# A change to a kernel

A Trainium2 kernel in raw Bass. Each change is traced through the code before it is run; then its result is given, and at the end why.

## The inputs

From the reference program:

~~~python
kernel_name = 'mk_xattn_ffn_d2_seqx_r4_2a03cb'
~~~

The reference program's inputs, by name, type and shape:

~~~text
x: float32 [4, 512, 512]
ctx_2048: float32 [4, 1024, 512]
mask_BxS2_bk0: bool [4, 1024]
L0_xattn_decay: float32 []
L0_xattn_W_in: float32 [512, 512]
L0_xattn_b_in: float32 [512]
L0_xattn_W_out: float32 [512, 512]
L0_xattn_b_out: float32 [512]
L0_xattn_gamma: float32 [512]
L0_xattn_beta: float32 [512]
L0_ffn_SU_ug: float32 [512]
L0_ffn_SU_dp: float32 [2048]
L0_ffn_Wscale_ug: float32 [4096]
L0_ffn_Wscale_dp: float32 [512]
L0_ffn_W_up: float32 [2048, 512]
L0_ffn_W_gate: float32 [2048, 512]
L0_ffn_W_down: float32 [512, 2048]
L1_ffn_gate_kernel: float32 [512, 32]
L1_ffn_gate_proj: float32 [32, 512, 192]
L1_ffn_up_proj: float32 [32, 512, 192]
L1_ffn_down_proj: float32 [32, 192, 512]
~~~

## The kernel

This version passes the check below. Parts that the changes do not touch are left out, as marked.

~~~python
from contextlib import ExitStack
import numpy as np
import concourse.bass as bass
from concourse import mybir
F32 = mybir.dt.float32
F16 = mybir.dt.float16
U8 = mybir.dt.uint8
I32 = mybir.dt.int32
ALU = mybir.AluOpType
ACT = mybir.ActivationFunctionType
AXX = mybir.AxisListType.X
P = 128
B, S, D, T2 = 4, 512, 512, 1024
KC = D // P
TT = S // P
NT = B * TT
INTER = 2048
FC = INTER // P
NE, M, TOPK = 32, 192, 8
ML = M - P
GU = 2 * M
EW = KC * GU + 2 * D
EH = EW // 2
# ... lines 24 to 26 left out
NTILE = NTOK * TOPK // P + NE
TABLE = NTILE + 8
LIST = NTOK // P
TW = D + NE
U = 8
# ... lines 32 to 36 left out
EPS = 1e-5
W_S = 256.0
U_S = 32.0
H_S = 64.0
# ... lines 41 to 43 left out
C_BIN, C_SUG, C_SDP, C_WU, C_WG, C_DEC = 0, KC, 2 * KC, 2 * KC + FC, 2 * KC + 2 * FC, 2 * KC + 3 * FC
NCOL = C_DEC + 1
def wait(eng, sem, value):
    if isinstance(value, int) and value <= 0:
        return
    eng.wait_ge(sem, value)
def wait_apart(eng, sem, value, passed):
    eng.wait_ge(sem, value)
    eng.sem_inc(passed, 1)
def build(nc, a_x, a_ctxT, a_ctx, a_mask, a_winT, a_woutT, a_cols, a_rows, a_wupT, a_wgateT, a_wdT,
          a_gk, a_exp, a_ident, a_had, a_tri, d_exp, d_list, d_tok, a_out):
    ctx = ExitStack()
    with ctx:
        def sb(name, shape, dt):
            return ctx.enter_context(nc.sbuf_tensor(name, shape, dt))
        def sem(name):
            return ctx.enter_context(nc.semaphore(name))
        X = sb("X", [P, NT * D], F32)
        HT = sb("HT", [P, 8192], F32)
        Z = sb("Z", [P, TT, D], F32)
        SUMM = sb("SUMM", [P, B, D], F32)
        ROWS = sb("ROWS", [P, 4, D], F32)
        COLS = sb("COLS", [P, NCOL], F32)
        BIG = sb("BIG", [P, 24576], F32)
        EX = sb("EX", [P, 3072], F32)
        ident = sb("ident", [P, P], F32)
# ... lines 70 to 79 stand in the diff
        cm = sb("cm", [P, KC, B], F32)
        sT = sb("sT", [P, KC, B], F32)
        valid = sb("valid", [P, B], F32)
        attn = sb("attn", [P, 2, 6], F32)
        nw = sb("nw", [P, 4, TT], F32)
        gk = sb("gk", [P, KC, NE], F32)
        gkh = sb("gkh", [P, KC, NE], F16)
        gkl = sb("gkl", [P, KC, NE], F16)
        tri = sb("tri", [P, 4, P], F16)
# ... lines 89 to 91 left out
        SELS = sb("SELS", [P, NE], F16)
# ... lines 93 to 100 left out
        PS = ctx.enter_context(nc.psum_tensor("PS", [P, 8, 512], F32))
        def f16(t, start, shape):
            n = int(np.prod(shape)) // 2
            v = t[:, start:start + n].bitcast(F16)
            if len(shape) == 2:
                return v.rearrange("p (a b) -> p a b", a=shape[0])
            return v
        def f32(t, start, shape):
            v = t[:, start:start + int(np.prod(shape))]
            if len(shape) == 2:
                return v.rearrange("p (a b) -> p a b", a=shape[0])
            return v
        cxT = [f32(BIG, i * 4096, (KC, T2)) for i in range(2)]
        winT = f32(BIG, 8192, (KC, D))
        woutT = f32(BIG, 10240, (KC, D))
        vrow = BIG[:, 12288:12288 + T2]
# ... lines 117 to 124 stand in the diff
        wh = f16(BIG, 0, (KC, 2 * INTER))
# ... lines 126 to 135 stand in the diff
        al = [f16(EX, 2560 + i * 256, (512,)) for i in range(2)]
        qh = f16(HT, 0, (KC, 2 * S))
        ql = f16(HT, 2048, (KC, 2 * S))
        cTst = f32(HT, 4096, (KC, T2))
        cTh = [f16(BIG, i * 8192, (KC, T2)) for i in range(2)]
        cTl = [f16(BIG, i * 8192 + 2048, (KC, T2)) for i in range(2)]
        cNh = [f16(BIG, i * 8192 + 4096, (KEYC, D)) for i in range(2)]
        cNl = [f16(BIG, i * 8192 + 6144, (KEYC, D)) for i in range(2)]
# ... lines 144 to 150 left out
        spare_rows = BIG[:, 15360:15360 + NE * LIST].bitcast(I32)
# ... lines 152 to 179 left out
        TCMP = ex(TABLE // 2, F16)
        CE = ex(1)
        CI = ex(2, I32)
        CH = ex(1, F16)
        TWK = ex(4 * TABLE, p=1).rearrange("p (a t) -> p a t", a=4)
        TAB = ex(5 * TABLE, I32, p=1).rearrange("p (a t) -> p a t", a=5)
        TCUM = ex(NE, I32, p=1)
# ... lines 187 to 207 stand in the diff
        s_g, s_u, s_silu, s_a, s_ah, s_al, s_dn, s_x2 = (sem(n) for n in (
            "gate_product", "up_product", "silu_ready", "hidden_ready", "hidden_hi", "hidden_lo",
            "down_used_hidden", "ffn_added"))
        s_passed, s_ppassed, s_spassed = sem("wait_passed"), sem("pool_wait_passed"), sem("sync_wait_passed")
        s_bias, s_val = sem("bias_ready"), sem("valid_ready")
        s_cth, s_ctl, s_cnh, s_cnl = (sem(n) for n in ("keys_hi", "keys_lo", "values_hi", "values_lo"))
        s_sc, s_s, s_mx, s_nm, s_p, s_pt, s_pth, s_ptl, s_rc, s_rv, s_rd, s_xr = (sem(n) for n in (
# ... lines 215 to 217 left out
        s_gkh, s_gkl, s_rc0 = sem("router_hi"), sem("router_lo"), sem("router_consts")
# ... lines 219 to 225 left out
        s_lst, s_zst, s_gst, s_res, s_zr, s_spare, s_idx = (sem(n) for n in (
            "lists_cleared", "tokens_stored", "routing_weights_stored", "residual_stored", "zero_row_ready",
            "spare_rows_cleared", "lists_landed"))
        s_tp, s_tq, s_tab = sem("table_product"), sem("table_step"), sem("tables_ready")
        s_wl = sem("expert_landed")
        s_gi = sem("tile_rows_ready")
        s_xg = [sem(f"tile_gathered{i}") for i in range(U)]
        s_add = [sem(f"tile_added{i}") for i in range(V)]
        s_xt, s_xh, s_xl, s_ug, s_es, s_ea, s_at, s_ah2, s_al2, s_ed, s_y = (sem(n) for n in (
# ... lines 235 to 250 stand in the diff
                sp.dma_start(cxT[b % 2], a_ctxT[b].rearrange("(k p) t -> p k t", p=P)).then_inc(s_cx[b % 2], 16)
# ... lines 252 to 259 stand in the diff
            for c in range(8):
                if c >= 2:
                    sp.wait_ge(s_wul, c - 1)
                src = (up, gate)[c % 2]
                sp.dma_start(wst[c % 2], src[:, :, (c // 2) * 512:(c // 2 + 1) * 512]).then_inc(s_ws[c % 2], 16)
            def load_half(e, h):
                src = a_exp[bass.ds(e, 1), :, h * EH:(h + 1) * EH].rearrange("a p w -> p (a w)")
                sp.dma_start(est[h], src).then_inc(s_est[h], 16)
            def store_half(e, h):
                dst = d_exp[bass.ds(e, 1), :, :].rearrange("a p w -> p (a w)")
# ... lines 270 to 275 stand in the diff
            with sp.Fori(0, NE - 1) as e:
                for h in range(2):
# ... lines 278 to 316 left out
            def load_expert(e, h):
                src = d_exp[bass.ds(e, 1), :, :].rearrange("a p w -> p (a w)")
# ... lines 319 to 329 left out
            with sp.Fori(1, NE // 2) as i:
                for h in range(2):
                    wait_apart(sp, s_wl, i * 32 + 16 * h, s_spassed)
                    done = sp.value_load(TCUM[0:1, bass.ds(i * 2 + (h - 2), 1)], min_val=1, max_val=NTILE + 1)
                    sp.wait_ge(s_ed, done)
                    load_expert(i * 2 + h, h)
            for w in range(V):
# ... lines 337 to 344 stand in the diff
                      allow_small_or_imprecise_dtypes=True).then_inc(s_rc0, 1)
            pool.memset(SELS[:, :], 0.0).then_inc(s_ss, 1)
# ... lines 347 to 374 stand in the diff
                    wait_apart(pool, s_pos, it * 2 + (j + 1), s_ppassed)
                    for t in range(TT):
                        for c in range(TOPK):
                            pool.indirect_dma_start(d_list, bass.IndirectOffsetOnAxis(ap=POS[:, j, t, c:c + 1], axis=0),
# ... lines 379 to 403 left out
            def add(t, u):
                first = pool.value_load(TAB[0:1, 4, bass.ds(t, 1)], min_val=0, max_val=NTILE - 1)
# ... lines 406 to 412 left out
            for u in range(U):
                gather(u + AHEAD, (u + AHEAD) % U, 1 if u + AHEAD >= U else None)
                add(u, u)
            with pool.Fori(1, NTILE // U) as it:
                for u in range(U):
                    t = it * U + u
                    gather(t + AHEAD, (u + AHEAD) % U, it * (U // V) + (u + AHEAD - U) // V + 1)
# ... lines 420 to 475 stand in the diff
            def values_hi(b, p):
                act.wait_ge(s_cN, b * 16 + 16)
                act.activation(cNh[p], cNst, ACT.Copy, scale=C_S).then_inc(s_cnh, 1)
            def exp_tile(t, l):
                act.wait_ge(s_nm, t + 1)
                if l:
                    act.wait_ge(s_pt, t)
# ... lines 483 to 489 stand in the diff
            act.wait_ge(s_gk, 16)
            act.activation(gkh[:, :, :], gk[:, :, :], ACT.Copy, scale=E_S).then_inc(s_gkh, 1)
            act.wait_ge(s_x2, NT)
            with act.Fori(0, B // 2) as it:
# ... lines 494 to 530 left out
            with act.Fori(0, NTILE // U) as it:
# ... lines 532 to 536 left out
                    tile_silu(t + 1, (u + 1) % 2)
        @block.vector
# ... lines 539 to 545 stand in the diff
            dve.wait_ge(s_pre, 3)
            v.tensor_scalar(SG[:, 0, :], SG[:, 0, :], U_S, None, ALU.mult).then_inc(s_pre, 1)
            dve.wait_ge(s_dec, 1)
            v.tensor_tensor_scan(vrow, sm[:, 0:1].to_broadcast([P, T2]), ones, 0.0, ALU.mult, ALU.add)\
                .then_inc(s_pre, 1)
            dve.wait_ge(s_pre, 5)
            v.reduce_sum(sm[:, 1:2], vrow, AXX).then_inc(s_pre, 1)
            dve.wait_ge(s_pre, 6)
            v.tensor_scalar(sm[:, 2:2 + KC], COLS[:, C_BIN:C_BIN + KC], sm[:, 1:2], 1.0 / T2, ALU.mult, ALU.mult)\
                .then_inc(s_pre, 1)
            for b in range(B):
                dve.wait_ge(s_cx[b % 2], 16 * (b // 2 + 1))
                for k in range(KC):
                    if b or k:
                        dve.wait_ge(s_ttr, b * KC + k)
                    v.tensor_tensor_reduce(out=junk, in0=cxT[b % 2][:, k, :], in1=vrow[:, ::-1], scale=1.0, scalar=0.0,
                                           op0=ALU.mult, op1=ALU.add, accum_out=cm[:, k, b:b + 1]).then_inc(s_ttr, 1)
            dve.wait_ge(s_st, 1)
            dve.wait_ge(s_pre, 7)
# ... lines 565 to 594 stand in the diff
                for t in range(TT):
# ... lines 596 to 604 stand in the diff
                v.tensor_scalar(var, mv[:, :, 1], EPS, None, ALU.add).then_inc(s_nw, 1)
                dve.wait_ge(s_nw, steps + 1)
                v.tensor_scalar(work.bitcast(I32), var.bitcast(I32), 1, None, ALU.logical_shift_right).then_inc(s_nw, 1)
                dve.wait_ge(s_nw, steps + 2)
                v.tensor_scalar(y.bitcast(I32), work.bitcast(I32), -1, MAGIC, ALU.mult, ALU.add).then_inc(s_nw, 1)
                v.tensor_scalar(half, var, -0.5, None, ALU.mult).then_inc(s_nw, 1)
                for i in range((NEWTON - 4) // 3):
                    dve.wait_ge(s_nw, steps + (4 + 3 * i))
                    v.tensor_tensor(work, y, half, ALU.mult).then_inc(s_nw, 1)
                    dve.wait_ge(s_nw, steps + (5 + 3 * i))
                    v.tensor_tensor(work, work, y, ALU.mult).then_inc(s_nw, 1)
                    dve.wait_ge(s_nw, steps + (6 + 3 * i))
                    v.scalar_tensor_tensor(y, work, 1.5, y, ALU.add, ALU.mult).then_inc(s_nw, 1)
                dve.wait_ge(s_nw, steps + NEWTON)
            def normalise(q, tile, rstd):
                wait(dve, s_tr, q * 4)
# ... lines 621 to 668 stand in the diff
                if h == 0:
                    v.scalar_tensor_tensor(eol, est[0], E_S, eoh, ALU.mult, ALU.subtract).then_inc(s_el, 1)
                else:
                    nl = EL - EH
                    v.scalar_tensor_tensor(eol[:, 0:nl], est[1][:, 0:nl], E_S, eoh[:, 0:nl], ALU.mult, ALU.subtract)\
                        .then_inc(s_el2, 1)
# ... lines 675 to 703 stand in the diff
            v.reduce_max(valid[:, :], mask.rearrange("p (b t) -> p b t", b=B), AXX).then_inc(s_val, 1)
# ... lines 705 to 707 left out
            dve.wait_ge(s_x2, NT)
            def keys_lo(b, p):
                dve.wait_ge(s_cth, b + 1)
                v.scalar_tensor_tensor(cTl[p], cTst, C_S, cTh[p], ALU.mult, ALU.subtract).then_inc(s_ctl, 1)
# ... lines 712 to 726 left out
            def readout_add(t, l, b):
# ... lines 728 to 731 left out
                v.tensor_tensor(attn[:, p, 4:5], attn[:, p, 3:4], valid[:, bass.ds(b, 1)], ALU.mult).then_inc(s_rv, 1)
                dve.wait_ge(s_rv, t + 1)
                dve.wait_ge(s_rd, t + 1)
                v.scalar_tensor_tensor(xt(t), PS[:, 6, :], attn[:, p, 4:5], xt(t), ALU.mult, ALU.add).then_inc(s_xr, 1)
            def round_lo(q, k, hi, lo, bank):
                dve.wait_ge(s_thi, q * 4 + (4 * B + k + 1))
# ... lines 738 to 744 stand in the diff
                v.tensor_scalar(RT[:, 0, :, :], PS[:, 7, 0:TT * NE].rearrange("p (t e) -> p t e", e=NE),
                                1.0 / (H_S * E_S), None, ALU.mult).then_inc(s_L, 1)
                wait_apart(dve, s_L, b + 1, s_passed)
                for t in range(TT):
                    v.max(M8[:, t, :], RT[:, 0, t, :]).then_inc(s_m8, 1)
                wait_apart(dve, s_m8, b * TT + TT, s_passed)
# ... lines 751 to 891 left out
        def _(pe):
            mm = nc.tensor.matmul
            pe.wait_ge(s_wio, 32)
            pe.wait_ge(s_ttr, B * KC)
            for ec in range(KC):
                for k in range(KC):
                    last = mm(PS[:, 0, ec * B:(ec + 1) * B], winT[:, k, ec * P:(ec + 1) * P], cm[:, k, :],
                              start=(k == 0), stop=(k == KC - 1))
            last.then_inc(s_st, 1)
            pe.wait_ge(s_sTb, 1)
            for b in range(B):
                wait(pe, s_summ, b - 1)
# ... lines 904 to 936 stand in the diff
                return mm(out, ll, rh, start=False, stop=last_group)
            def cols(t, k, at):
# ... lines 939 to 978 stand in the diff
                    pe.wait_ge(s_s, t - 1)
# ... lines 980 to 982 left out
                for n in range(2):
                    for k in range(KC):
                        last = three(PS[:, 2 * p + n, :], qh[:, k, l * P:(l + 1) * P], ql[:, k, l * P:(l + 1) * P],
# ... lines 986 to 988 left out
            def router_chunk(q, k, bank, copied):
                pe.wait_ge(s_tlo, copied)
                for t in range(TT):
                    last = nc.tensor.transpose(PS[:, bank, t * P:(t + 1) * P], Z[:, t, k * P:(k + 1) * P], ident[:, :])
                last.then_inc(s_tr, 1)
            def logits(q):
                pe.wait_ge(s_tlo, q * 4 + (4 * B + KC))
                for t in range(TT):
                    for k in range(KC):
                        ts = slice(t * P, (t + 1) * P)
                        last = three(PS[:, 7, t * NE:(t + 1) * NE], rh[:, k, ts], rl[:, k, ts], gkh[:, k, :], gkl[:, k, :],
                                     k == 0, k == KC - 1)
                last.then_inc(s_lg, 1)
            def rank(b):
                pe.wait_ge(s_sel, b + 1)
                pe.wait_ge(s_ss, b + 1)
                for t in range(TT):
# ... lines 1006 to 1009 left out
                    last = mm(out, tri[:, 2, :], SELS[:, :], start=False, stop=True)
                last.then_inc(s_rkp, 1)
            pe.wait_ge(s_gkl, 1)
            with pe.Fori(0, B // 2) as it:
# ... lines 1014 to 1019 left out
                for l in range(8):
# ... lines 1021 to 1028 left out
                    for c in range(KEYC):
                        last = nc.tensor.transpose(PS[:, 4 + c // 4, (c % 4) * P:(c % 4 + 1) * P], pr[:, c * P:(c + 1) * P], ident[:, :])
# ... lines 1031 to 1119 left out
    cols = asc(np.concatenate([column(L0_xattn_b_in), column(L0_ffn_SU_ug), column(L0_ffn_SU_dp),
                               column(ws[:INTER]), column(ws[INTER:]),
                               np.broadcast_to(np.reshape(np.asarray(L0_xattn_decay), (1, 1)), (P, 1))], axis=1))
    rows = asc(np.broadcast_to(np.stack([np.asarray(L0_xattn_gamma), np.asarray(L0_xattn_beta),
                                         np.asarray(L0_xattn_b_out), np.asarray(L0_ffn_Wscale_dp)])[None], (P, 4, D)))
    gate, up, down = (np.asarray(a) for a in (L1_ffn_gate_proj, L1_ffn_up_proj, L1_ffn_down_proj))
# ... lines 1126 to 1131 left out
    before = np.triu(np.ones((P, P)))
# ... lines 1133 to 1160 left out
~~~

## The check

Each version is built for the chip and then run in the instruction-level simulator with its race detector on. The run must end, and the outputs must be finite and agree with the reference within bounds. A version can fail by a data race, a semaphore race, a deadlock, NaN or inf, wrong values, a read of memory that it has not written, or a refusal by the build. The simulator fills memory that was never written with NaN and refuses most reads of bytes that still belong to an earlier tile.

## Change 1, to the kernel above

~~~diff
--- before.py
+++ after.py
@@ -70,10 +70,6 @@
         had = sb("had", [P, 2, P], F16)
         st = sb("st", [P, TT, 6], F32)
         mv = sb("mv", [P, TT, 2], F32)
-        ve = sb("ve", [P, TT], F32)
-        rs = sb("rs", [P, TT], F32)
-        epsc = sb("epsc", [P, TT], F32)
-        mhalf = sb("mhalf", [P, TT], F32)
         sm = sb("sm", [P, 16], F32)
         SG = sb("SG", [P, 2, FC], F32)
         SDPC = sb("SDPC", [P, FC], F32)
@@ -117,8 +113,8 @@
         ones = BIG[:, 13312:13312 + T2]
         junk = BIG[:, 14336:14336 + T2]
         sTb = Z[:, :, :].rearrange("p a b -> p (a b)").rearrange("p (i m) -> p i m", m=P)
-        WA = f32(HT, 0, (FC, P))
-        WB = f32(HT, 2048, (FC, P))
+        WA = [f32(X, TT * D, (FC, P)), f32(X, 2 * TT * D, (FC, P)), f32(HT, 2048, (FC, P))]
+        WB = f32(X, 3 * TT * D, (FC, P))
         Sh = f16(EX, 0, (FC, P))
         Sl = f16(EX, 1024, (FC, P))
         wst = [f32(HT, 4096 + i * 2048, (KC, 512)) for i in range(2)]
@@ -126,10 +122,14 @@
         wl = f16(BIG, 8192, (KC, 2 * INTER))
         w2h = f16(BIG, 16384, (FC, D))
         w2l = f16(BIG, 20480, (FC, D))
-        hh = f16(HT, 0, (KC, S))
-        hl = f16(HT, 1024, (KC, S))
-        uh = f16(HT, 2048, (KC, S))
-        ul = f16(HT, 3072, (KC, S))
+        hid = f16(HT, 0, (2 * 2 * KC * S,))
+        def had_hi(b, k):
+            return hid[:, bass.ds((b % 2) * (2 * KC * S) + k * S, S)]
+        def had_lo(b, k):
+            return hid[:, bass.ds((b % 2) * (2 * KC * S) + (KC + k) * S, S)]
+        Z16 = Z[:, :, :].bitcast(F16)
+        uh = [Z16[:, :, k * 2 * P:k * 2 * P + P] for k in range(KC)]
+        ul = [Z16[:, :, k * 2 * P + P:(k + 1) * 2 * P] for k in range(KC)]
         gs = [EX[:, i * 512:(i + 1) * 512] for i in range(2)]
         af = [EX[:, 1024 + i * 512:1536 + i * 512] for i in range(2)]
         ah = [f16(EX, 2048 + i * 256, (512,)) for i in range(2)]
@@ -187,21 +187,21 @@
         GIX = ex(U, I32)
         def xt(tile):
             return X[:, bass.ds(tile * D, D)]
-        s_const, s_wio, s_x, s_gk, s_mask, s_out = (sem(n) for n in (
-            "const_landed", "mixer_weights_landed", "x_landed", "router_landed", "mask_landed", "out_landed"))
+        s_const, s_rows, s_wio, s_x, s_gk, s_mask, s_out = (sem(n) for n in (
+            "const_landed", "rows_landed", "mixer_weights_landed", "x_landed", "router_landed", "mask_landed", "out_landed"))
         s_cx = [sem(f"mixer_context_landed{i}") for i in range(2)]
         s_ws = [sem(f"ffn_weights_landed{i}") for i in range(2)]
-        s_wd = sem("down_slice_landed")
+        s_wd = [sem(f"down_slice_landed{i}") for i in range(3)]
         s_cT, s_cN = sem("keys_landed"), sem("values_landed")
         s_est = [sem(f"expert_half_landed{i}") for i in range(2)]
         s_eh, s_el, s_el2, s_eo = sem("expert_half_hi"), sem("expert_half_lo"), sem("expert_rows_lo"), sem("expert_half_stored")
-        s_setup, s_dec, s_pre = sem("pool_consts_set"), sem("decay_gate_ready"), sem("mixer_step")
+        s_dec, s_pre = sem("decay_gate_ready"), sem("mixer_step")
         s_ttr, s_st, s_sT, s_sTb, s_smp, s_summ = (sem(n) for n in (
             "context_summed", "states_product", "states_ready", "states_spread", "summary_product", "summary_ready"))
-        s_fly, s_sh, s_sl, s_w2p, s_w2f, s_w2h, s_w2l = (sem(n) for n in (
-            "butterfly_done", "down_split_hi", "down_split_lo", "down_product", "down_scaled", "down_hi", "down_lo"))
+        s_fly, s_wsc, s_sh, s_sl, s_w2p, s_w2h, s_w2l = (sem(n) for n in (
+            "butterfly_done", "down_scaled", "down_split_hi", "down_split_lo", "down_product", "down_hi", "down_lo"))
         s_wuh, s_wul = sem("ffn_weights_hi"), sem("ffn_weights_lo")
-        s_bn, s_mv, s_ve, s_rs = (sem(n) for n in ("ln_stats", "ln_moments", "ln_var_eps", "ln_rstd"))
+        s_bn, s_mv = sem("ln_stats"), sem("ln_moments")
         s_z, s_h = sem("mixer_ln_step"), sem("normalised")
         s_tr, s_thi, s_tlo, s_hd = (sem(n) for n in (
             "transposed", "transposed_hi", "transposed_lo", "hadamard_done"))
@@ -235,16 +235,9 @@
             "tile_transposed", "tile_hi", "tile_lo", "tile_gate_up", "tile_silu", "tile_hidden", "hidden_transposed",
             "hidden_t_hi", "hidden_t_lo", "tile_down", "tile_weighted"))
         block = ctx.enter_context(nc.Block())
-        NCONST = 5
         @block.sync
         def _(sp):
             sp.dma_start(COLS[:, :], a_cols).then_inc(s_const, 16)
-            sp.dma_start(ROWS[:, :, :], a_rows).then_inc(s_const, 16)
-            sp.dma_start(ident[:, :], a_ident).then_inc(s_const, 16)
-            sp.dma_start(had[:, :, :], a_had).then_inc(s_const, 16)
-            sp.dma_start(tri[:, :, :], a_tri).then_inc(s_const, 16)
-            sp.wait_ge(s_rc0, 1)
-            sp.dma_start(d_list.rearrange("(p c) a -> p (c a)", p=P), spare_rows).then_inc(s_lst, 16)
             for b in range(B):
                 if b >= 2:
                     sp.wait_ge(s_ttr, (b - 1) * KC)
@@ -252,8 +245,16 @@
                 if b == 1:
                     sp.dma_start(winT, a_winT.rearrange("(k p) e -> p k e", p=P)).then_inc(s_wio, 16)
                     sp.dma_start(woutT, a_woutT.rearrange("(k p) e -> p k e", p=P)).then_inc(s_wio, 16)
-            sp.dma_start(X[:, :].rearrange("p (t d) -> p t d", d=D),
-                         a_x.rearrange("(t p) d -> p t d", p=P)).then_inc(s_x, 16)
+                    sp.dma_start(ROWS[:, :, :], a_rows).then_inc(s_rows, 16)
+                    sp.dma_start(ident[:, :], a_ident).then_inc(s_rows, 16)
+                    sp.dma_start(had[:, :, :], a_had).then_inc(s_rows, 16)
+                    sp.dma_start(tri[:, :, :], a_tri).then_inc(s_rows, 16)
+            def load_x(first, last):
+                sp.dma_start(X[:, first * D:last * D].rearrange("p (t d) -> p t d", d=D),
+                             a_x[first * P:last * P, :].rearrange("(t p) d -> p t d", p=P)).then_inc(s_x, 16)
+            load_x(0, TT)
+            sp.wait_ge(s_rc0, 1)
+            sp.dma_start(d_list.rearrange("(p c) a -> p (c a)", p=P), spare_rows).then_inc(s_lst, 16)
             sp.dma_start(gk[:, :, :], a_gk.rearrange("(k p) e -> p k e", p=P)).then_inc(s_gk, 16)
             up = a_wupT.rearrange("(k p) f -> p k f", p=P)
             gate = a_wgateT.rearrange("(k p) f -> p k f", p=P)
@@ -270,6 +271,8 @@
                 nl = (EH, EL - EH)[h]
                 sp.dma_start(dst[:, h * EH:(h + 1) * EH], eoh).then_inc(s_eo, 16)
                 sp.dma_start(dst[:, EW + h * EH:EW + h * EH + nl], eol[:, 0:nl]).then_inc(s_eo, 16)
+            sp.wait_ge(s_w2l, 4 * FC)
+            load_x(TT, NT)
             sp.wait_ge(s_wul, 8)
             for h in range(2):
                 load_half(0, h)
@@ -337,8 +340,6 @@
                 sp.wait_ge(s_add[w], 16 + 16 * (NTILE // V))
         @block.gpsimd
         def _(pool):
-            pool.memset(epsc[:, :], EPS).then_inc(s_setup, 1)
-            pool.memset(mhalf[:, :], -0.5).then_inc(s_setup, 1)
             pool.iota(spare_rows, pattern=[[0, NE * LIST]], base=NTOK, channel_multiplier=1).then_inc(s_rc0, 1)
             pool.iota(IDS[:, :], pattern=[[P, NT]], base=0, channel_multiplier=1).then_inc(s_rc0, 1)
             pool.iota(EOFF[:, :, :], pattern=[[0, TT], [LIST, NE]], base=1, channel_multiplier=0,
@@ -347,28 +348,25 @@
             pool.sem_inc(s_idu, 1)
             pool.sem_inc(s_eo, 1)
             pool.sem_inc(s_ed, 1)
+            def load_slice(s):
+                pool.dma_start(WA[s % 3], a_wdT[:, s * P:(s + 1) * P].rearrange("(c p) d -> p c d", p=P))\
+                    .then_inc(s_wd[s % 3], 16)
+            for s in range(3):
+                load_slice(s)
             for s in range(4):
-                if s:
-                    pool.wait_ge(s_sl, s)
-                pool.dma_start(WA, a_wdT[:, s * P:(s + 1) * P].rearrange("(c p) d -> p c d", p=P)).then_inc(s_wd, 16)
-                pool.wait_ge(s_wd, 16 * (s + 1))
-                if s:
-                    pool.wait_ge(s_w2l, s)
-                src, dst = WA, WB
-                for n, h in enumerate((1, 2, 4, 8)):
+                pool.wait_ge(s_wd[s % 3], 16 * (s // 3 + 1))
+                src, dst = WA[s % 3], WB
+                for n, h in enumerate((1, 2)):
                     i = src.rearrange("p (g t h) d -> p g t (h d)", t=2, h=h)
                     q = dst.rearrange("p (g t h) d -> p g t (h d)", t=2, h=h)
-                    if n:
-                        pool.wait_ge(s_fly, 8 * s + 2 * n)
+                    if s or n:
+                        pool.wait_ge(s_fly, 4 * s + 2 * n)
                     pool.tensor_tensor(q[:, :, 0, :], i[:, :, 0, :], i[:, :, 1, :], ALU.add).then_inc(s_fly, 1)
                     pool.tensor_tensor(q[:, :, 1, :], i[:, :, 0, :], i[:, :, 1, :], ALU.subtract).then_inc(s_fly, 1)
                     src, dst = dst, src
-            pool.wait_ge(s_setup, 2)
-            with pool.Fori(0, 3 * B) as n:
-                pool.wait_ge(s_mv, n * TT + TT)
-                pool.tensor_tensor(ve[:, :], mv[:, :, 1], epsc[:, :], ALU.add).then_inc(s_ve, 1)
-                pool.wait_ge(s_ve, n + 1)
-                pool.tensor_tensor(rs[:, :], ve[:, :], mhalf[:, :], ALU.pow).then_inc(s_rs, 1)
+                if s == 1:
+                    pool.wait_ge(s_sl, 1)
+                    load_slice(3)
             pool.wait_ge(s_lst, 16)
             with pool.Fori(0, B // 2) as it:
                 for j in range(2):
@@ -420,56 +418,73 @@
                     add(t, u)
         @block.scalar
         def _(act):
-            act.wait_ge(s_const, 16 * NCONST)
-            act.wait_ge(s_lst, 16)
+            act.wait_ge(s_const, 16)
             act.activation(sm[:, 0:1], COLS[:, C_DEC:C_DEC + 1], ACT.Sigmoid).then_inc(s_dec, 1)
-            for s in range(4):
-                act.wait_ge(s_fly, 8 * (s + 1))
-                if s:
-                    act.wait_ge(s_w2p, 4 * s)
-                act.activation(Sh, WA, ACT.Copy, scale=W_S).then_inc(s_sh, 1)
-                act.wait_ge(s_w2f, FC * (s + 1))
-                act.activation(w2h[:, :, s * P:(s + 1) * P], WB, ACT.Copy).then_inc(s_w2h, 1)
-            act.wait_ge(s_summ, B)
-            for c in range(8):
-                act.wait_ge(s_ws[c % 2], 16 * (c // 2 + 1))
-                o = (c % 2) * INTER + (c // 2) * 512
-                act.activation(wh[:, :, o:o + 512], wst[c % 2], ACT.Copy, scale=W_S).then_inc(s_wuh, 1)
-            def transposed_hi(q, e, dst, bank, scale, sem_in):
-                act.wait_ge(sem_in, q)
-                act.activation(dst, PS[:, bank, :], ACT.Copy, scale=scale).then_inc(s_thi, 1)
-            def ffn_prep(b):
-                for k in range(KC):
-                    transposed_hi(b * 4 + (k + 1), None, uh[:, k, :], 4 + k % 2, COLS[:, C_SUG + k:C_SUG + k + 1], s_tr)
-                for j in range(KC):
-                    transposed_hi(b * 4 + (j + 1), None, hh[:, j, :], 4 + j % 2, 1.0, s_hd)
-            def ffn_chunk(F, f, p, first):
+            def fold_split_hi(s):
+                act.wait_ge(s_wsc, s + 1)
+                wait(act, s_w2p, 4 * s)
+                act.activation(Sh, WA[s % 3], ACT.Copy, scale=W_S).then_inc(s_sh, 1)
+            def fold_hi(s):
+                for c in range(FC):
+                    act.wait_ge(s_w2p, 4 * s + c // 4 + 1)
+                    act.activation(w2h[:, c, s * P:(s + 1) * P], PS[:, 4 + c // 4, (c % 4) * P:(c % 4 + 1) * P], ACT.Copy,
+                                   scale=SDPC[:, c:c + 1]).then_inc(s_w2h, 1)
+            def ffn_weights_hi(first, last):
+                for c in range(first, last):
+                    act.wait_ge(s_ws[c % 2], 16 * (c // 2 + 1))
+                    o = (c % 2) * INTER + (c // 2) * 512
+                    act.activation(wh[:, :, o:o + 512], wst[c % 2], ACT.Copy, scale=W_S).then_inc(s_wuh, 1)
+            def transposed_hi(count, dst, bank, scale):
+                act.wait_ge(s_tr, count)
+                src = PS[:, bank, :]
+                if len(dst.shape) == 3:
+                    src = src.rearrange("p (a n) -> p a n", n=P)
+                act.activation(dst, src, ACT.Copy, scale=scale).then_inc(s_thi, 1)
+            def chunk_hi(b, k):
+                transposed_hi(b * 4 + (k + 1), uh[k], 2 + k % 2, COLS[:, C_SUG + k:C_SUG + k + 1])
+            def hadamard_hi(b, j):
+                act.wait_ge(s_hd, b * 4 + (j + 1))
+                act.activation(had_hi(b, j), PS[:, 2 + j % 2, :], ACT.Copy).then_inc(s_thi, 1)
+            def ffn_chunk(F, f, p):
                 act.wait_ge(s_g, F + 1)
-                if not first:
-                    act.wait_ge(s_a, F - 1)
-                act.activation(gs[p], PS[:, 2 * p, :], ACT.Silu, scale=SG[:, 1, f]).then_inc(s_silu, 1)
+                act.activation(gs[p], PS[:, 0, :], ACT.Silu, scale=SG[:, 1, f]).then_inc(s_silu, 1)
                 act.wait_ge(s_a, F + 1)
-                if not first:
-                    act.wait_ge(s_dn, F - 1)
                 act.activation(ah[p], af[p], ACT.Copy).then_inc(s_ah, 1)
             def split_half(e, h):
                 act.wait_ge(s_est[h], e * 16 + 16)
                 act.wait_ge(s_eo, e * 64 + (1 + 32 * h))
                 act.activation(eoh, est[h], ACT.Copy, scale=E_S).then_inc(s_eh, 1)
-            def ffn_batch(b):
-                for p in range(2):
-                    ffn_chunk(b * FC + p, slice(p, p + 1), p, True)
-                    split_half(b * (FC // 2), p)
-                with act.Fori(1, FC // 2) as i:
+            def ffn_chunks(b, first, last):
+                with act.Fori(first // 2, last // 2) as i:
                     for p in range(2):
-                        ffn_chunk(b * FC + i * 2 + p, bass.ds(i * 2 + p, 1), p, False)
+                        ffn_chunk(b * FC + i * 2 + p, bass.ds(i * 2 + p, 1), p)
                         split_half(b * (FC // 2) + i, p)
-            act.wait_ge(s_pre, 2)
-            ffn_prep(0)
+            fold_split_hi(0)
+            fold_hi(0)
+            fold_split_hi(1)
+            for k in range(KC):
+                chunk_hi(0, k)
+            for j in range(KC):
+                hadamard_hi(0, j)
+            fold_hi(1)
+            fold_split_hi(2)
+            act.wait_ge(s_lst, 16)
+            ffn_weights_hi(0, 4)
+            fold_split_hi(3)
+            fold_hi(2)
+            ffn_weights_hi(4, 8)
+            fold_hi(3)
             with act.Fori(0, B - 1) as b:
-                ffn_batch(b)
-                ffn_prep(b + 1)
-            ffn_batch(B - 1)
+                ffn_chunks(b, 0, FC // 2)
+                for f in range(FC // 2, FC):
+                    ffn_chunk(b * FC + f, slice(f, f + 1), f % 2)
+                    split_half(b * (FC // 2) + f // 2, f % 2)
+                    if f in (8, 9):
+                        for k in (2 * f - 16, 2 * f - 15):
+                            chunk_hi(b + 1, k)
+                    if 11 <= f < 15:
+                        hadamard_hi(b + 1, f - 11)
+            ffn_chunks(B - 1, 0, FC)
             def keys_hi(b, p):
                 act.wait_ge(s_cT, b * 16 + 16)
                 act.activation(cTh[p], cTst, ACT.Copy, scale=C_S).then_inc(s_cth, 1)
@@ -483,7 +498,7 @@
                 act.activation(pr, sc, ACT.Exp, bias=attn[:, l % 2, 1:2], accum_out=attn[:, l % 2, 2:3])\
                     .then_inc(s_p, 1)
             def round_hi(q, k, dst, bank):
-                transposed_hi(q * 4 + (k + 1), None, dst, bank, H_S, s_tr)
+                transposed_hi(q * 4 + (k + 1), dst, bank, H_S)
             def router_exp(b):
                 act.wait_ge(s_dif, b + 1)
                 act.activation(RT[:, 3, :, :], RT[:, 2, :, :], ACT.Exp).then_inc(s_rex, 1)
@@ -539,7 +554,7 @@
         def _(dve):
             v = nc.vector
             v.memset(ones, 1.0).then_inc(s_pre, 1)
-            dve.wait_ge(s_const, 16 * NCONST)
+            dve.wait_ge(s_const, 16)
             v.tensor_scalar(SG[:, :, :], COLS[:, C_WU:C_WU + 2 * FC].rearrange("p (a f) -> p a f", a=2),
                             1.0 / (W_S * D ** 0.5), None, ALU.mult).then_inc(s_pre, 1)
             v.tensor_scalar(SDPC[:, :], COLS[:, C_SDP:C_SDP + FC], INTER ** -0.5, None, ALU.mult).then_inc(s_pre, 1)
@@ -565,30 +580,32 @@
             for k in range(KC):
                 v.tensor_scalar(sT[:, k, :], PS[:, 0, k * B:(k + 1) * B], 1.0 / T2, sm[:, 2 + k:3 + k],
                                 ALU.mult, ALU.add).then_inc(s_sT, 1)
+            dve.wait_ge(s_rows, 64)
             dve.wait_ge(s_sT, KC)
             v.tensor_copy(sTb, sT[:, :, :].rearrange("p k b -> p (k b)").unsqueeze(2).to_broadcast([P, KC * B, P]))\
                 .then_inc(s_sTb, 1)
             for b in range(B):
                 dve.wait_ge(s_smp, b + 1)
                 v.tensor_tensor(SUMM[:, b, :], PS[:, 1 + b % 2, :], ROWS[:, 2, :], ALU.add).then_inc(s_summ, 1)
-            for s in range(4):
+            def fold_split_lo(s):
+                dve.wait_ge(s_fly, 4 * (s + 1))
+                v.tensor_tensor(WA[s % 3], WA[s % 3], ROWS[:, 3, s * P:(s + 1) * P].unsqueeze(1).to_broadcast([P, FC, P]),
+                                ALU.mult).then_inc(s_wsc, 1)
+                dve.wait_ge(s_wsc, s + 1)
                 dve.wait_ge(s_sh, s + 1)
-                v.scalar_tensor_tensor(Sl, WA, W_S, Sh, ALU.mult, ALU.subtract).then_inc(s_sl, 1)
+                v.scalar_tensor_tensor(Sl, WA[s % 3], W_S, Sh, ALU.mult, ALU.subtract).then_inc(s_sl, 1)
+            def fold_lo(s):
                 for c in range(FC):
-                    if c % 4 == 0:
-                        dve.wait_ge(s_w2p, 4 * s + c // 4 + 1)
-                    v.scalar_tensor_tensor(WB[:, c, :], PS[:, 4 + c // 4, (c % 4) * P:(c % 4 + 1) * P],
-                                           SDPC[:, c:c + 1], ROWS[:, 3, s * P:(s + 1) * P], ALU.mult, ALU.mult)\
-                        .then_inc(s_w2f, 1)
-                dve.wait_ge(s_w2h, s + 1)
-                dve.wait_ge(s_w2f, FC * (s + 1))
-                v.tensor_tensor(w2l[:, :, s * P:(s + 1) * P], WB, w2h[:, :, s * P:(s + 1) * P], ALU.subtract)\
-                    .then_inc(s_w2l, 1)
-            for c in range(8):
-                dve.wait_ge(s_wuh, c + 1)
-                o = (c % 2) * INTER + (c // 2) * 512
-                v.scalar_tensor_tensor(wl[:, :, o:o + 512], wst[c % 2], W_S, wh[:, :, o:o + 512],
-                                       ALU.mult, ALU.subtract).then_inc(s_wul, 1)
+                    dve.wait_ge(s_w2h, FC * s + c + 1)
+                    v.scalar_tensor_tensor(w2l[:, c, s * P:(s + 1) * P], PS[:, 4 + c // 4, (c % 4) * P:(c % 4 + 1) * P],
+                                           SDPC[:, c:c + 1], w2h[:, c, s * P:(s + 1) * P], ALU.mult, ALU.subtract)\
+                        .then_inc(s_w2l, 1)
+            def ffn_weights_lo(first, last):
+                for c in range(first, last):
+                    dve.wait_ge(s_wuh, c + 1)
+                    o = (c % 2) * INTER + (c // 2) * 512
+                    v.scalar_tensor_tensor(wl[:, :, o:o + 512], wst[c % 2], W_S, wh[:, :, o:o + 512],
+                                           ALU.mult, ALU.subtract).then_inc(s_wul, 1)
             def moments(n, src):
                 for t in range(TT):
                     v.bn_stats(st[:, t, :], src(t)).then_inc(s_bn, 1)
@@ -596,9 +613,6 @@
                     wait_apart(dve, s_bn, n * TT + (t + 1), s_passed)
                     v.bn_aggr(mv[:, t, :], st[:, t, :]).then_inc(s_mv, 1)
                 dve.wait_ge(s_mv, n * TT + TT)
-            def stats(n, src):
-                moments(n, src)
-                dve.wait_ge(s_rs, n + 1)
             def inverse_root(m):
                 steps = m * NEWTON
                 var, half, y, work = (nw[:, i, :] for i in range(4))
@@ -621,48 +635,52 @@
                 for t in range(TT):
                     v.tensor_scalar(Z[:, t, :], xt(tile + t), mv[:, t, 0:1], rstd[:, t:t + 1],
                                     ALU.subtract, ALU.mult).then_inc(s_h, 1)
-            def mixer_ln(b, tile):
-                stats(b * 3, lambda t: xt(tile + t))
-                wait(dve, s_tr, b * 4)
-                for t in range(TT):
-                    v.tensor_scalar(Z[:, t, :], xt(tile + t), mv[:, t, 0:1], rs[:, t:t + 1],
-                                    ALU.subtract, ALU.mult).then_inc(s_z, 1)
-                for t in range(TT):
-                    dve.wait_ge(s_z, b * 20 + (t + 1))
-                    v.tensor_tensor(Z[:, t, :], Z[:, t, :], summ(b), ALU.add).then_inc(s_z, 1)
-                wait_apart(dve, s_z, b * 20 + 8, s_passed)
-                stats(b * 3 + 1, lambda t: Z[:, t, :])
-                for t in range(TT):
-                    v.scalar_tensor_tensor(Z[:, t, :], Z[:, t, :], mv[:, t, 0:1], ROWS[:, 0, :],
-                                           ALU.subtract, ALU.mult).then_inc(s_z, 1)
-                for t in range(TT):
-                    v.tensor_tensor(xt(tile + t), xt(tile + t), ROWS[:, 1, :], ALU.add).then_inc(s_z, 1)
-                for t in range(TT):
-                    dve.wait_ge(s_z, b * 20 + (13 + t))
-                    v.scalar_tensor_tensor(xt(tile + t), Z[:, t, :], rs[:, t:t + 1], xt(tile + t),
-                                           ALU.mult, ALU.add).then_inc(s_z, 1)
-                wait_apart(dve, s_z, b * 20 + 20, s_passed)
-                stats(b * 3 + 2, lambda t: xt(tile + t))
-                normalise(b, tile, rs)
+            def mixer_ln(b, stage):
+                tile = b * TT
+                rstd = nw[:, 2, :]
+                if stage == 0:
+                    moments(b * 3, lambda t: xt(tile + t))
+                elif stage == 1:
+                    inverse_root(b * 3)
+                    for t in range(TT):
+                        v.scalar_tensor_tensor(Z[:, t, :], xt(tile + t), rstd[:, t:t + 1], summ(b), ALU.mult, ALU.add)\
+                            .then_inc(s_z, 1)
+                elif stage == 2:
+                    wait_apart(dve, s_z, b * 16 + 4, s_passed)
+                    moments(b * 3 + 1, lambda t: Z[:, t, :])
+                elif stage == 3:
+                    inverse_root(b * 3 + 1)
+                    for t in range(TT):
+                        v.scalar_tensor_tensor(Z[:, t, :], Z[:, t, :], mv[:, t, 0:1], ROWS[:, 0, :],
+                                               ALU.subtract, ALU.mult).then_inc(s_z, 1)
+                    for t in range(TT):
+                        v.tensor_tensor(xt(tile + t), xt(tile + t), ROWS[:, 1, :], ALU.add).then_inc(s_z, 1)
+                elif stage == 4:
+                    for t in range(TT):
+                        dve.wait_ge(s_z, b * 16 + (9 + t))
+                        v.scalar_tensor_tensor(xt(tile + t), Z[:, t, :], rstd[:, t:t + 1], xt(tile + t),
+                                               ALU.mult, ALU.add).then_inc(s_z, 1)
+                elif stage == 5:
+                    wait_apart(dve, s_z, b * 16 + 16, s_passed)
+                    moments(b * 3 + 2, lambda t: xt(tile + t))
+                elif stage == 6:
+                    inverse_root(b * 3 + 2)
+                else:
+                    normalise(b, tile, rstd)
             def summ(b):
                 return SUMM[:, :, :].rearrange("p b d -> p (b d)")[:, bass.ds(b * D, D)]
-            def ffn_prep_lo(b):
-                for k in range(KC):
-                    dve.wait_ge(s_thi, b * 8 + (k + 1))
-                    v.scalar_tensor_tensor(ul[:, k, :], PS[:, 4 + k % 2, :], COLS[:, C_SUG + k:C_SUG + k + 1], uh[:, k, :],
-                                           ALU.mult, ALU.subtract).then_inc(s_tlo, 1)
-                for j in range(KC):
-                    dve.wait_ge(s_thi, b * 8 + (5 + j))
-                    v.tensor_tensor(hl[:, j, :], PS[:, 4 + j % 2, :], hh[:, j, :], ALU.subtract).then_inc(s_tlo, 1)
-            def ffn_chunk(F, f, p, first):
+            def chunk_lo(b, k):
+                dve.wait_ge(s_thi, b * 8 + (k + 1))
+                v.scalar_tensor_tensor(ul[k], PS[:, 2 + k % 2, :].rearrange("p (a n) -> p a n", n=P),
+                                       COLS[:, C_SUG + k:C_SUG + k + 1], uh[k], ALU.mult, ALU.subtract).then_inc(s_tlo, 1)
+            def hadamard_lo(b, j):
+                dve.wait_ge(s_thi, b * 8 + (5 + j))
+                v.tensor_tensor(had_lo(b, j), PS[:, 2 + j % 2, :], had_hi(b, j), ALU.subtract).then_inc(s_tlo, 1)
+            def ffn_chunk(F, f, p):
                 dve.wait_ge(s_silu, F + 1)
                 dve.wait_ge(s_u, F + 1)
-                if not first:
-                    dve.wait_ge(s_ah, F - 1)
-                v.scalar_tensor_tensor(af[p], PS[:, 2 * p + 1, :], SG[:, 0, f], gs[p], ALU.mult, ALU.mult).then_inc(s_a, 1)
+                v.scalar_tensor_tensor(af[p], PS[:, 1, :], SG[:, 0, f], gs[p], ALU.mult, ALU.mult).then_inc(s_a, 1)
                 dve.wait_ge(s_ah, F + 1)
-                if not first:
-                    dve.wait_ge(s_dn, F - 1)
                 v.tensor_tensor(al[p], af[p], ah[p], ALU.subtract).then_inc(s_al, 1)
             def split_half(e, h):
                 dve.wait_ge(s_eh, e * 2 + (h + 1))
@@ -675,29 +693,48 @@
                     dve.wait_ge(s_el2, e + 1)
                     v.scalar_tensor_tensor(eoh[ML:P, nl:EH], est[1][ML:P, nl:EH], E_S, eoh[ML:P, nl:EH],
                                            ALU.mult, ALU.subtract).then_inc(s_el, 1)
-            def ffn_batch(b):
-                for p in range(2):
-                    ffn_chunk(b * FC + p, slice(p, p + 1), p, True)
-                    split_half(b * (FC // 2), p)
-                with dve.Fori(1, FC // 2) as i:
+            def ffn_chunks(b):
+                with dve.Fori(0, FC // 2) as i:
                     for p in range(2):
-                        ffn_chunk(b * FC + i * 2 + p, bass.ds(i * 2 + p, 1), p, False)
+                        ffn_chunk(b * FC + i * 2 + p, bass.ds(i * 2 + p, 1), p)
                         split_half(b * (FC // 2) + i, p)
             def ffn_add(b):
                 dve.wait_ge(s_dn, b * FC + FC)
                 for t in range(TT):
                     v.scalar_tensor_tensor(xt(b * TT + t), PS[:, 4 + t, :], 1.0 / (U_S * W_S), xt(b * TT + t),
                                            ALU.mult, ALU.add).then_inc(s_x2, 1)
+            fold_split_lo(0)
             dve.wait_ge(s_x, 16)
             dve.wait_ge(s_summ, B)
-            mixer_ln(0, 0)
-            ffn_prep_lo(0)
+            for stage in range(8):
+                mixer_ln(0, stage)
+            fold_split_lo(1)
+            for k in range(KC):
+                chunk_lo(0, k)
+            fold_lo(0)
+            for j in range(KC):
+                hadamard_lo(0, j)
+            fold_split_lo(2)
+            fold_lo(1)
+            ffn_weights_lo(0, 4)
+            fold_split_lo(3)
+            fold_lo(2)
+            ffn_weights_lo(4, 8)
+            fold_lo(3)
+            dve.wait_ge(s_x, 32)
             with dve.Fori(0, B - 1) as b:
-                ffn_batch(b)
-                mixer_ln(b + 1, b * TT + TT)
+                for f in range(FC):
+                    ffn_chunk(b * FC + f, slice(f, f + 1), f % 2)
+                    split_half(b * (FC // 2) + f // 2, f % 2)
+                    if f < 8:
+                        mixer_ln(b + 1, f)
+                    if f in (8, 9):
+                        for k in (2 * f - 16, 2 * f - 15):
+                            chunk_lo(b + 1, k)
+                    if 11 <= f < 15:
+                        hadamard_lo(b + 1, f - 11)
                 ffn_add(b)
-                ffn_prep_lo(b + 1)
-            ffn_batch(B - 1)
+            ffn_chunks(B - 1)
             ffn_add(B - 1)
             dve.wait_ge(s_mask, 16)
             v.tensor_scalar(bias, mask, 1.0, 1e30, ALU.subtract, ALU.mult).then_inc(s_bias, 1)
@@ -738,7 +775,7 @@
                 v.scalar_tensor_tensor(lo, PS[:, bank, :], H_S, hi, ALU.mult, ALU.subtract).then_inc(s_tlo, 1)
             def layer_norm(m, b):
                 moments(m + 3 * B, lambda t: xt(b * TT + t))
-                inverse_root(m)
+                inverse_root(m + 3 * B)
                 normalise(m + B, b * TT, nw[:, 2, :])
             def choose(b, j):
                 dve.wait_ge(s_lg, b + 1)
@@ -904,33 +941,31 @@
                 for k in range(KC):
                     last = mm(PS[:, 1 + b % 2, :], sTb[:, k * B + b, :], woutT[:, k, :], start=(k == 0), stop=(k == KC - 1))
                 last.then_inc(s_smp, 1)
-            for s in range(4):
+            def fold(s):
                 pe.wait_ge(s_sl, s + 1)
                 for g in range(4):
-                    if s:
-                        pe.wait_ge(s_w2f, FC * (s - 1) + 4 * (g + 1))
-                    mm(PS[:, 4 + g, :], had[:, 0, :], Sh[:, 4 * g:4 * g + 4, :], start=True, stop=False)
-                    mm(PS[:, 4 + g, :], had[:, 0, :], Sl[:, 4 * g:4 * g + 4, :], start=False, stop=True).then_inc(s_w2p, 1)
+                    wait(pe, s_w2l, FC * (s - 1) + 4 * (g + 1))
+                    for i in range(4):
+                        sign = bin(i & g).count("1") % 2
+                        mm(PS[:, 4 + g, :], had[:, sign, :], Sh[:, 4 * i:4 * i + 4, :], start=(i == 0), stop=False)
+                        last = mm(PS[:, 4 + g, :], had[:, sign, :], Sl[:, 4 * i:4 * i + 4, :], start=False, stop=(i == 3))
+                    last.then_inc(s_w2p, 1)
+            def transpose_chunk(E, k, bank):
+                wait(pe, s_tlo, E + (k - 1))
+                for t in range(TT):
+                    last = nc.tensor.transpose(PS[:, bank + k % 2, t * P:(t + 1) * P], Z[:, t, k * P:(k + 1) * P], ident[:, :])
+                last.then_inc(s_tr, 1)
             def transposes(q, E, bank):
                 pe.wait_ge(s_h, q * TT + TT)
                 for k in range(KC):
-                    wait(pe, s_tlo, E + (k - 1))
-                    for t in range(TT):
-                        last = nc.tensor.transpose(PS[:, bank + k % 2, t * P:(t + 1) * P], Z[:, t, k * P:(k + 1) * P], ident[:, :])
-                    last.then_inc(s_tr, 1)
-            def ffn_prep(b):
-                wait(pe, s_x2, b * TT)
-                transposes(b, b * 8, 4)
-                pe.wait_ge(s_tlo, b * 8 + KC)
-                for j in range(KC):
-                    if j >= 2:
-                        pe.wait_ge(s_tlo, b * 8 + (KC + j - 1))
-                    for i in range(KC):
-                        sign = bin(i & j).count("1") % 2
-                        mm(PS[:, 4 + j % 2, :], had[:, sign, :], uh[:, i, :], start=(i == 0), stop=False)
-                        last = mm(PS[:, 4 + j % 2, :], had[:, sign, :], ul[:, i, :], start=False, stop=(i == KC - 1))
-                    last.then_inc(s_hd, 1)
-                pe.wait_ge(s_tlo, b * 8 + 2 * KC)
+                    transpose_chunk(E, k, bank)
+            def hadamard(b, j):
+                pe.wait_ge(s_tlo, b * 8 + max(KC, KC + j - 1))
+                for i in range(KC):
+                    sign = bin(i & j).count("1") % 2
+                    mm(PS[:, 2 + j % 2, :], had[:, sign, :], uh[i], start=(i == 0), stop=False)
+                    last = mm(PS[:, 2 + j % 2, :], had[:, sign, :], ul[i], start=False, stop=(i == KC - 1))
+                last.then_inc(s_hd, 1)
             def three(out, lh, ll, rh, rl, first, last_group):
                 mm(out, lh, rh, start=first, stop=False)
                 mm(out, lh, rl, start=False, stop=False)
@@ -939,40 +974,61 @@
                 if isinstance(at, int):
                     return t[:, k, at:at + P]
                 return t[:, k, bass.ds(at, P)]
-            def up_gate(F, f, p, first):
-                if not first:
-                    pe.wait_ge(s_a, F - 1)
-                for half, bank, done in ((1, 2 * p, s_g), (0, 2 * p + 1, s_u)):
+            def up_gate(F, b, f):
+                for half, done, read in ((1, s_g, s_silu), (0, s_u, s_a)):
+                    if not isinstance(F, int) or F:
+                        pe.wait_ge(read, F)
                     for k in range(KC):
                         at = f * P + half * INTER
-                        last = three(PS[:, bank, :], cols(wh, k, at), cols(wl, k, at), hh[:, k, :], hl[:, k, :], k == 0, k == KC - 1)
+                        last = three(PS[:, 1 - half, :], cols(wh, k, at), cols(wl, k, at), had_hi(b, k), had_lo(b, k),
+                                     k == 0, k == KC - 1)
                     last.then_inc(done, 1)
             def down(F, f, p, first, end):
                 pe.wait_ge(s_al, F + 1)
-                pe.wait_ge(s_ah, F + 1)
                 for t in range(TT):
                     a, b_ = ah[p][:, t * P:(t + 1) * P], al[p][:, t * P:(t + 1) * P]
                     fs = slice(f, f + 1) if isinstance(f, int) else bass.ds(f, 1)
                     rh, rl = w2h[:, fs, :].rearrange("p a d -> p (a d)"), w2l[:, fs, :].rearrange("p a d -> p (a d)")
                     last = three(PS[:, 4 + t, :], a, b_, rh, rl, first, end)
                 last.then_inc(s_dn, 1)
-            def ffn_batch(b):
-                up_gate(b * FC, 0, 0, True)
-                up_gate(b * FC + 1, 1, 1, True)
-                down(b * FC, 0, 0, True, False)
-                with pe.Fori(0, FC // 2 - 1) as i:
-                    up_gate(b * FC + i * 2 + 2, i * 2 + 2, 0, False)
-                    down(b * FC + i * 2 + 1, i * 2 + 1, 1, False, False)
-                    up_gate(b * FC + i * 2 + 3, i * 2 + 3, 1, False)
-                    down(b * FC + i * 2 + 2, i * 2 + 2, 0, False, False)
+            def ffn_step(b, f, p, first=False):
+                up_gate(b * FC + f + 1, b, f + 1)
+                down(b * FC + f, f, p, first, False)
+            def ffn_steps(b, last):
+                for p in range(2):
+                    ffn_step(b, p, p, p == 0)
+                with pe.Fori(1, last // 2) as i:
+                    for p in range(2):
+                        ffn_step(b, i * 2 + p, p)
+            pe.wait_ge(s_rows, 64)
+            fold(0)
+            transposes(0, 0, 2)
+            fold(1)
+            for j in range(KC):
+                hadamard(0, j)
+            fold(2)
+            fold(3)
+            pe.wait_ge(s_tlo, 2 * KC)
+            pe.wait_ge(s_wul, 8)
+            up_gate(0, 0, 0)
+            pe.wait_ge(s_w2l, 4 * FC)
+            with pe.Fori(0, B - 1) as b:
+                ffn_steps(b, FC // 2)
+                for f in range(FC // 2, FC - 1):
+                    if f == 8:
+                        pe.wait_ge(s_h, b * TT + 2 * TT)
+                    if f in (8, 9):
+                        for k in (2 * f - 16, 2 * f - 15):
+                            transpose_chunk(b * 8 + 8, k, 2)
+                    if f >= 11:
+                        hadamard(b + 1, f - 11)
+                    ffn_step(b, f, f % 2)
+                pe.wait_ge(s_tlo, b * 8 + (8 + 2 * KC))
+                up_gate(b * FC + FC, b + 1, 0)
                 down(b * FC + FC - 1, FC - 1, 1, False, True)
-            pe.wait_ge(s_w2l, 4)
-            ffn_prep(0)
-            pe.wait_ge(s_wul, 8)
-            with pe.Fori(0, B - 1) as b:
-                ffn_batch(b)
-                ffn_prep(b + 1)
-            ffn_batch(B - 1)
+            ffn_steps(B - 1, FC - 2)
+            ffn_step(B - 1, FC - 2, 0)
+            down(B * FC - 1, FC - 1, 1, False, True)
             def scores(t, l, b):
                 p = l % 2
                 if l >= 2:
~~~

### Trace

1. Hunks in diff order.
 - `ve`, `rs`, `epsc`, `mhalf` go.
 - `WA` becomes three buffers (X twice, HT once). `WB` moves to X.
 - `hid` double-buffers the Hadamard output in HT 0–4096. `uh`/`ul` become fp16 views of Z.
 - Semaphores: `s_rows`, `s_wsc`, and a list `s_wd` are added. `s_setup`, `s_ve`, `s_rs`, `s_w2f` go.
 - sync: constants split off to `s_rows`; X loaded in two parts.
 - gpsimd: two butterfly levels instead of four; the rsqrt loop goes.
 - scalar, vector: folds interleaved, `mixer_ln` in eight stages inside the FFN loop.
 - tensor: `fold` does the group butterfly; gate in bank 0, up in bank 1, transposes and Hadamard in banks 2/3.

2. Buffers. `TT*D` = 2048 = `FC*P`. So `WA[0]` is X 2048–4096, `WA[1]` X 4096–6144, `WB` X 6144–8192, `WA[2]` HT 2048–4096. `load_x(0, TT)` writes X 0–2048 only. `load_x(TT, NT)` follows `sp.wait_ge(s_w2l, 4 * FC)`, which stands behind every fold read. `s_x` reaches 32 only after the vector queue passed `s_x` 16, since its own `s_w2l` increments come later.

3. Pool butterfly. Slice 0: level 1 WA→WB (`s_fly` 2), level 2 after wait 2, WB→WA (`s_fly` 4). Slice 1 starts after wait 4, so WB is free. Slice 3 reuses `WA[0]`: `pool.wait_ge(s_sl, 1)`, and `s_sl` 1 follows `s_sh` 1, so both readers are finished. Its wait is `s_wd[0]` ≥ 32; two loads of 16. Closed.

4. Fold mathematics. Chunks within each group of four are combined by h = 1, 2; `fold` sums groups i with `sign = bin(i & g)...`, giving h = 4, 8, and the 128-wide factor from `had`. The row scale acts on d and commutes with the transform; SDPC is applied after it. Values agree with the old order. `s_rows` 64 covers `ROWS`, `ident`, `had` before the first use on vector and tensor. SDPC is written before `s_pre` 3, which vector waits for long before `s_wsc`, so ScalarE sees it.

5. Prelude for a cycle. Tensor: fold 0 (`s_sl` 1), transposes 0 (`s_h` 4), fold 1, Hadamard, fold 2, fold 3. Vector split 1 needs `s_sh` 2; ScalarE reaches it after `fold_hi(0)`, which needs `s_w2p` 4 from fold 0. Chunk 2 needs `s_tlo` 1, and `chunk_lo(0,0)` follows split 1. Fold 1 needs `s_w2l` 4..16 from `fold_lo(0)`, after `chunk_lo`. Split 2 needs `s_sh` 3, after `fold_hi(1)`. Split 3 needs `s_wsc` 4 and `s_sh` 4, after four weight chunks on both queues. No cycle.

6. Do ScalarE and VectorE read one PSUM bank together in the folds? For slices 0 and 1, `fold_lo(s)` follows split s+1, which waits on an `s_sh` issued after `fold_hi(s)`: ordered. For slice 2 ScalarE runs `fold_split_hi(3)` before `fold_hi(2)`; vector waits only `s_w2h` 16·2+c+1. So ScalarE may read chunk c+1 of bank 4 while VectorE reads chunk c. Slice 3 is alike. The Trainium skill's PSUM page says reads against reads on one bank and quadrant do collide on silicon. Both are reads, with no bytes changed; whether the race detector counts that pair is not shown by the code. This stays a possible failure.

7. Z reuse. `uh[k]` fills the first 128 halves of chunk k's 256 fp16 slots, `ul[k]` the rest, exactly the bytes of `Z[:, t, k*P:(k+1)*P]`. ScalarE waits `s_tr` b·4+k+1, incremented by the last transpose of that chunk. Stage 1 of the next batch overwrites Z only after `hadamard_lo(b,3)`, behind `s_hd` 4b+4. Closed. The old sTb in Z is read before `s_summ` reaches B.

8. Layer norm. Dropping the mean in stage 1 shifts a row by a constant, removed by the second norm. `s_z` per batch: 4 + 8 + 4 = 16; waits 4, 9+t, 16 fit. `inverse_root` indices 3b, 3b+1, 3b+2 and m+3B count on without a gap; `nw[:, 2]` is rewritten only after `s_z` 4, then 16, then the `s_h`→`s_tr`→`s_thi` chain. EPS is added inside it.

9. Main loop, single banks. Gate F waits `s_silu` ≥ F, up F waits `s_a` ≥ F. ScalarE's removed `s_a` F−1 is implied by chunk F−1's wait `s_a` F. The removed `s_dn` F−1: `s_u` F+1 comes from `up_gate(F)`, queued after `down(F-2)`; the skill states matmuls complete in order. So ah and al are free. `s_al` F−1 is implied the same way for af.

10. The removed `wait(pe, s_x2, b * TT)`: does down restart banks 4–7 under `ffn_add`? First down of batch b+1 waits `s_al`, incremented by a vector instruction queued after `ffn_add(b)`; VectorE is strict FIFO. Closed.

11. Loop trips. f=8: `s_h` 8 for b=0 comes from stage 7 after vector chunk 7, whose `s_u` 8 came from step 6. Chunks 2,3 at f=9 wait `s_tlo` 9, 10 from `chunk_lo` after chunk 8. Hadamard 2 at f=13 waits 13, after vector chunk 11; the final wait 16 comes after chunk 14, whose up product is step 13. The last batch: steps 0–13, 14, then down 15. No deadlock.

12. Banks 2/3: chunk 0 of b+1 waits b·8+7, Hadamard 2's low half in bank 2; chunk 1 waits b·8+8. `hid` for (b+1)%2 is written behind `s_hd`, after the earlier batch's products. `b % 2` on a loop value is a new expression form; nothing printed refuses it.

13. Forecast: no certain fault. The riskiest access is the concurrent fold reads of slices 2 and 3, harmless to the bytes; the riskiest overwrite, Z by `uh`, is closed by `act.wait_ge(s_tr, count)`. A pass is the likelier result, with a bank conflict next.

Verdict before the run: it passes the check (chance of passing: 66 in 100).

### Result

The version failed with a data race.

~~~text
PsumBankConflict: PSUM bank conflict (core 0): DVE READ(PS) and the earlier Activation READ(PS) both use PSUM bank 4, partitions 0-31, and nothing orders them: the earlier instruction is Activation instruction #53 and engine DVE is only synchronized with Activation instructions through #50.
Prior Instruction I-1941 : ACT Activation wait:S[down_product]>=9 out=[dt.float16@BIG_set+34560:[[49152, 128], [1, 128]]] in=[dt.float32@PS_set+2432:[[4096, 128], [1, 128]], 0, dt.float32@SDPC_set+3:[[16, 128], [1, 1]], 0] func=ActivationFunctionType.Copy  update:S[down_hi]++1
Current Instruction I-2903 : DVE TensorScalarPtr wait:S[down_hi]>=33 out=[dt.float16@BIG_set+41216:[[49152, 128], [1, 128]]] in=[dt.float32@PS_set+2048:[[4096, 128], [1, 128]], dt.float32@SDPC_set:[[16, 128], [1, 1]], dt.float16@BIG_set+33024:[[49152, 128], [1, 128]]] op0=AluOpType.mult reverse0=False op1=AluOpType.subtract reverse1=False apply_transpose=False is_tensor_scalar_addr=False is_scalar_tensor_tensor=True is_tensor_tensor_scan=False negate_second_output=False  update:S[down_lo]++1
~~~

## Trying a fix

Step 6 found it. Current is `fold_lo(2)`, c=0, released by `down_hi` 33; prior is `fold_hi(2)`, c=3, at PS+2432, also bank 4. A whole group must be awaited: FC·s + 4·(c//4 + 1), so VectorE enters a bank only after ScalarE's four reads of it.

~~~diff
--- before.py
+++ after.py
@@ -597,5 +597,5 @@
             def fold_lo(s):
                 for c in range(FC):
-                    dve.wait_ge(s_w2h, FC * s + c + 1)
+                    dve.wait_ge(s_w2h, FC * s + 4 * (c // 4 + 1))
                     v.scalar_tensor_tensor(w2l[:, c, s * P:(s + 1) * P], PS[:, 4 + c // 4, (c % 4) * P:(c % 4 + 1) * P],
                                            SDPC[:, c:c + 1], w2h[:, c, s * P:(s + 1) * P], ALU.mult, ALU.subtract)\
~~~

Counts 36, 40, 44 and 48 in slice 2 put each bank's VectorE reads behind ScalarE's, and slice 3 gains the same. `fold_hi(s)` needs only `s_w2p`, which never waits for `fold_lo(s)`, so no cycle arises. ScalarE returns to a bank only after `fold(s+1)`, behind `s_w2l`. Banks 2 and 3 already alternate through `s_thi` and `s_tlo`. The remaining risk is a fault in the loop or in left-out lines that this early stop hid. Chance of passing: 80 in 100.

The patched version passed the check.

The run confirms that waiting for a whole bank's four ScalarE reads clears the conflict, and that nothing hid behind it in the check; the patched version was not run on a chip. The patch cures the fault, in slices 2 and 3 alike. It gives up the overlap of VectorE's first chunks of a bank with ScalarE's later chunks of that bank; overlap across different banks stays.

## Why change 1 failed

Two engines may not use one PSUM bank and quadrant unordered, reads against reads included. The rule is on the Trainium skill's PSUM page, and the check enforces it. A chip would be harmed if the reads overlap: the page measures such reads raising `PSUM_COLLISION`, with mostly wrong data. In the passing kernel ScalarE read SBUF here, `act.activation(w2h[:, :, s * P:(s + 1) * P], WB, ACT.Copy)`; in the folds VectorE was the only one of the two to read these banks.

The trace in hindsight. Step 6 cited the rule, then left the pair "a possible failure" because "whether the race detector counts that pair is not shown by the code". Step 13 called the reads "harmless to the bytes". That is false in what matters: the cited page says colliding readers mostly get wrong data.

The orders settle it before a run. ScalarE has `fold_split_hi(3)` then `fold_hi(2)`, so the vector queue's `s_sh` 4 proves nothing about `fold_hi(2)`. Slices 0 and 1 are covered by `s_sh` 2 and 3, as step 6 said. Slice 3 has the same gap, since `s_wuh` 8 precedes `fold_hi(3)`; the patched version closes it too.

Step 9 is loose: the wait removed before VectorE writes `af` was `s_ah` F−1, not `s_al`. It remains implied, through `dve.wait_ge(s_ah, F + 1)` in the chunk before.

To carry over. When two engines use one PSUM bank on the same 32-partition quadrant, every pair of their accesses needs an order, reads included and whatever columns they touch. A wait that counts only the chunk about to be read leaves the other engine's later accesses to that bank unordered, unless another wait covers them, as `s_sh` does in slices 0 and 1, or those accesses wait in their turn.
